# A change to a kernel

A Trainium2 kernel in raw Bass. Each change is traced through the code before it is run; then its result is given, and at the end why.

## The inputs

From the reference program:

~~~python
kernel_name = 'mk_prb_d1_jaxref_r8_880fde'
_drawn_inputs = setup_inputs
def setup_inputs(seed: int=0):
    np.random.seed(seed)
    _w = jnp.asarray
    def _L0_attn_setup():
        import jax, jax.numpy as jnp
        import numpy as np
        N_HEADS = 16
        D_HEAD = 128
        D_MODEL = 256
        MAXLEN = 256
        key = jax.random.key(seed)
        ks = jax.random.split(key, 9)
        b, t = (2, 256)
        hd = N_HEADS * D_HEAD
        init = 0.02
        return {'x': jax.random.normal(ks[0], (b, t, D_MODEL), dtype=jnp.float32), 'Wq': jax.random.normal(ks[1], (D_MODEL, hd), dtype=jnp.float32) * init, 'bq': jnp.zeros((hd,), dtype=jnp.float32), 'Wk': jax.random.normal(ks[2], (D_MODEL, hd), dtype=jnp.float32) * init, 'bk': jnp.zeros((hd,), dtype=jnp.float32), 'Wv': jax.random.normal(ks[3], (D_MODEL, hd), dtype=jnp.float32) * init, 'bv': jnp.zeros((hd,), dtype=jnp.float32), 'Wo': jax.random.normal(ks[4], (hd, D_MODEL), dtype=jnp.float32) * init, 'bo': jnp.zeros((D_MODEL,), dtype=jnp.float32)}
    _L0_attn_in = _L0_attn_setup()
    def _L0_ffn_setup():
        import jax, jax.numpy as jnp
        import numpy as np
        TOPK = 6
        CAP = 128
        ROUTE_SCALE = 1.0
        key = jax.random.key(seed)
        k = jax.random.split(key, 6)
        B, T, C = (2, 256, 256)
        E, H, HS = (64, 32, 64)
        std = 0.01
        return {'x': jax.random.normal(k[0], (B, T, C), jnp.float32), 'w_gate': jax.random.normal(k[1], (C, E), jnp.float32) * std, 'w_shared_up': jax.random.normal(k[2], (C, 2 * HS), jnp.float32) * std, 'w_shared_down': jax.random.normal(k[3], (HS, C), jnp.float32) * std, 'w_up': jax.random.normal(k[4], (E, C, 2 * H), jnp.float32) * std, 'w_down': jax.random.normal(k[5], (E, H, C), jnp.float32) * std}
    _L0_ffn_in = _L0_ffn_setup()
    _d = {'L0_attn_x': _L0_attn_in['x'], 'L0_attn_Wq': _L0_attn_in['Wq'], 'L0_attn_bq': _L0_attn_in['bq'], 'L0_attn_Wk': _L0_attn_in['Wk'], 'L0_attn_bk': _L0_attn_in['bk'], 'L0_attn_Wv': _L0_attn_in['Wv'], 'L0_attn_bv': _L0_attn_in['bv'], 'L0_attn_Wo': _L0_attn_in['Wo'], 'L0_attn_bo': _L0_attn_in['bo'], 'L0_ffn_w_gate': _L0_ffn_in['w_gate'], 'L0_ffn_w_shared_up': _L0_ffn_in['w_shared_up'], 'L0_ffn_w_shared_down': _L0_ffn_in['w_shared_down'], 'L0_ffn_w_up': _L0_ffn_in['w_up'], 'L0_ffn_w_down': _L0_ffn_in['w_down']}
    _x0 = _d['L0_attn_x']
    _d['L0_attn_x'] = jax.random.normal(jax.random.fold_in(jax.random.key(seed), 1), (4, 1024, 256), dtype=_x0.dtype)
    del _x0
    return _d
def setup_inputs(seed=0):
    import zlib
    import numpy as np
    out = dict(_drawn_inputs(seed))
    spreads = {'L0_attn_bq': (0.0, 0.8),
     'L0_attn_bk': (0.0, 0.8),
     'L0_attn_bv': (0.0, 0.1),
     'L0_attn_bo': (0.0, 0.1)}
    factors = {'L0_attn_Wq': 8.0,
     'L0_attn_Wk': 8.0,
     'L0_ffn_w_gate': 8.0,
     'L0_ffn_w_shared_up': 8.0,
     'L0_ffn_w_shared_down': 8.0,
     'L0_ffn_w_up': 8.0,
     'L0_ffn_w_down': 8.0}
    for name, (base, spread) in spreads.items():
        noise = np.random.default_rng([zlib.crc32(name.encode()), seed]).standard_normal(out[name].shape)
        drawn = base * np.exp(spread * noise) if base else spread * noise
        out[name] = jnp.asarray(drawn.astype(out[name].dtype))
    for name, factor in factors.items():
        out[name] = (out[name] * factor).astype(out[name].dtype)
    return out
~~~

## The kernel

This version passes the check below. Parts that the changes do not touch are left out, as marked.

~~~python
from contextlib import ExitStack
import concourse.bass as bass
from concourse import mybir
F32 = mybir.dt.float32
BF16 = mybir.dt.bfloat16
F16 = mybir.dt.float16
RMAX = bass.bass_isa.ReduceOp.max
U32 = mybir.dt.uint32
ALU = mybir.AluOpType
ACT = mybir.ActivationFunctionType
AX = mybir.AxisListType
P = 128
# ... lines 13 to 20 left out
def causal_attention_with_moe(nc, x, Wq, bq, Wk, bk, Wv, bv, Wo, bo, w_gate, w_sup, w_sdown, w_up, w_down, out):
    B, T, C = x.shape
    HD = Wq.shape[1]
    D = 128
    H = HD // D
    SCALE = float(D) ** -0.5
    KC = C // P
    NT = B * T // P
    TB = T // P
    TPH = T // H
# ... lines 31 to 37 left out
    assert C == 256 and T == 1024 and H == 16 and E == 64 and EG * HE == P and H * D == HD
    xn_d = nc.dram_tensor("xn_rows", (P, TB, C), F32, kind="Internal").ap()
    xnT_d = nc.dram_tensor("xn_columns", (P, 2, KC, NT * P), F16, kind="Internal").ap()
# ... lines 41 to 44 left out
    with ExitStack() as ctx:
        def sb(name, shape, dt=F32):
            return ctx.enter_context(nc.sbuf_tensor(name, shape, dt))
        def sem(name):
            return ctx.enter_context(nc.semaphore(name))
# ... lines 50 to 55 left out
        wq = sb("wq", [P, 2, KC, HD], F16)
        wk = sb("wk", [P, 2, KC, HD], F16)
        wv = sb("wv", [P, 2, KC, HD], F16)
        wo = sb("wo", [P, 2, H, C], F16)
        bkT = sb("bkT", [P, H])
        bq_rows = sb("bq_rows", [P, D], F16)
        bq_pick = sb("bq_pick", [P, H], F16)
# ... lines 63 to 76 left out
        w_gs = sb("w_gs", [P, KC, E + 2 * HS])
# ... lines 78 to 103 left out
        xnt = bsb("xnt", [P, KC, 2 * P])
        gy = bsb("gy", [P, 2, 2 * HS])
        xnth = bsb("xnth", [P, 2, KC, 2 * P], F16)
# ... lines 107 to 155 left out
        bt_low = sem("bt_low")
        xt_stored = sem("xt_stored")
        bg_done = sem("bg_done")
        bg_copy = sem("bg_copy")
        bg_exp = sem("bg_exp")
        z_taken = sem("z_taken")
        top_step = sem("top_step")
        index_ready = sem("index_ready")
        chosen_ready = sem("chosen_ready")
        gate_step = sem("gate_step")
        sh_ready = sem("sh_ready")
        mask_step = sem("mask_step")
        bh_done = sem("bh_done")
        bh_copy = sem("bh_copy")
        bd_half = sem("bd_half")
        bd_done = sem("bd_done")
        bd_added = sem("bd_added")
        slot_step = sem("slot_step")
        base_step = sem("base_step")
        picked_ready = sem("picked_ready")
        slot_sum = sem("slot_sum")
        slot_ready = sem("slot_ready")
        wexp_ready = sem("wexp_ready")
# ... lines 179 to 185 stand in the diff
        q_low = sem("q_low")
        k_done = sem("k_done")
        k_high = sem("k_high")
        k_low = sem("k_low")
        v_done = sem("v_done")
        v_high = sem("v_high")
        v_low = sem("v_low")
        s_done = sem("s_done")
        s_max = sem("s_max")
        p_exp = sem("p_exp")
        p_high = sem("p_high")
        p_low = sem("p_low")
        pT_in = [sem(f"pT_in{n}") for n in range(5)]
        o_done = sem("o_done")
        o_high = sem("o_high")
        o_low = sem("o_low")
        y_done = sem("y_done")
        y_added = sem("y_added")
        r_step = sem("r_step")
        wmax_step = sem("wmax_step")
        bounds_ready = sem("bounds_ready")
        wscale_step = sem("wscale_step")
        scale_ready = sem("scale_ready")
        whigh = sem("whigh")
        wsplit = [sem(f"wsplit{n}") for n in range(4)]
        wload = [sem(f"wload{n}") for n in range(4)]
        scattered = [sem(f"scattered{n}") for n in range(6)]
        ex_in = [sem(f"ex_in{u}") for u in range(2)]
        eup_in = [sem(f"eup_in{u}") for u in range(2)]
        edn_in = [sem(f"edn_in{u}") for u in range(2)]
        et_done = sem("et_done")
        eta_ready = sem("eta_ready")
        etd_ready = sem("etd_ready")
        eu_done = sem("eu_done")
        eg_exp = sem("eg_exp")
        eh_step = sem("eh_step")
        eh_ready = sem("eh_ready")
        eht_done = sem("eht_done")
        eht_ready = sem("eht_ready")
        ed_done = sem("ed_done")
        eo_a = sem("eo_a")
        eo_d = sem("eo_d")
        eo_stored = sem("eo_stored")
        gathered = [sem(f"gathered{u}") for u in range(2)]
# ... lines 230 to 235 stand in the diff
        yscale = sb("yscale", [P, TB])
        yleast = sb("yleast", [P, 1])
        pro = ExitStack()
        stg = [pro.enter_context(nc.sbuf_tensor(f"stg{n}", [P, KC * HD], F32)) for n in (2, 1, 0)][::-1]
        xn0 = pro.enter_context(nc.sbuf_tensor("xn0", [P, TB, C], F32))
        pro.close()
        stg = [t[:] for t in stg] + [resid[:, 2 * TB:, :].rearrange("p t c -> p (t c)")]
        tmp = ExitStack()
        probT = tmp.enter_context(nc.sbuf_tensor("probT", [P, 40, 2 * P], F16))
        prob16 = tmp.enter_context(nc.sbuf_tensor("prob16", [P, 2 * 3 * T], F16))
        prob = tmp.enter_context(nc.sbuf_tensor("prob", [P, 3 * T], F32))
        vh = tmp.enter_context(nc.sbuf_tensor("vh", [P, 2, 2, TB * D], F16))
        kT = tmp.enter_context(nc.sbuf_tensor("kT", [P, 2, 2, T], F16))
        qT = tmp.enter_context(nc.sbuf_tensor("qT", [P, 2, 2, T], F16))
        oT = tmp.enter_context(nc.sbuf_tensor("oT", [P, 2, 2, 2 * P], F16))
        tmp.close()
        ex = sb("ex", [P, 2, EG, C])
        exT = sb("exT", [P, 2, EG, KC, P])
        eup = sb("eup", [P, 2, EG, KC, 2 * HE])
        edn = sb("edn", [P, 2, C])
        eg = sb("eg", [P, 2, EG, HE])
        eh = sb("eh", [P, 2, EG, HE])
        ehT = sb("ehT", [P, 2, P])
        eo = sb("eo", [P, 2, EG, C])
        W_IN = 16 * 5
        S_BANK = (0, 1, 2, 3, 0, 2, 0, 2)
        S_FREED = (-2, -2, -1, -1, 1, 3, 4, 5)
        P_AT = (0, 128, 384, 1152, 2048, 384, 1152, 2048)
        P_REUSE = (8, 8, 5, 5, 5, 3, 3, 3)
        P_SLOT = (0, 1, 2, 3, 4, 2, 3, 4)
        PT_AT = (0, 4, 12, 24)
        NC = TB // 2
        MIX_LAG = 12
        NP = NT // 2
        ROWS = 2 * NP
        SPLIT = ROWS + 2
        GATES = E + 2 * HS
        PASSES = ((0, 0), (0, 1), (1, 0))
        def even_part(i):
            return i // 2 if i % 2 == 0 and i < ROWS else -1
        def odd_part(i):
# ... lines 277 to 284 stand in the diff
            at = S_BANK[j] % 2 * 512
            return ps_s[:, S_BANK[j] // 2, at + lo:at + hi]
        def high_cols(j):
            return prob16[:, 2 * P_AT[j]:2 * P_AT[j] + 2 * (j + 1) * P].rearrange("p (r n k) -> p r n k", n=2, k=P)[:, :, 0, :]
        def low_cols(j):
            return prob16[:, 2 * P_AT[j]:2 * P_AT[j] + 2 * (j + 1) * P].rearrange("p (r n k) -> p r n k", n=2, k=P)[:, :, 1, :]
        def prob_cols(j):
            return prob[:, P_AT[j]:P_AT[j] + (j + 1) * P]
        block = ctx.enter_context(nc.Block())
        views = [Wq.rearrange("(k p) n -> p k n", p=P), Wk.rearrange("(k p) n -> p k n", p=P),
                 Wv.rearrange("(k p) n -> p k n", p=P), Wo.rearrange("(h d) c -> d h c", d=D)]
        @block.sync
        def _(sp):
            sp.dma_start(resid[:, 0:TB, :], x_v[:, 0:TB, :]).then_inc(x_in[0], 16)
            sp.wait_ge(bias_zero, 1)
            for n, b in enumerate((bq, bq, bk, bv)):
                sp.dma_start(bias_rows[32 * n:32 * n + H, :], b.rearrange("(m d) -> m d", d=D)).then_inc(bias_in, 16)
            for n in (0, 1, 3, 2):
                sp.dma_start(stg[n].rearrange("p (k n) -> p k n", k=(KC, KC, KC, H)[n]), views[n]).then_inc(wload[n], 16)
            sp.dma_start(cvec[:], bo.partition_broadcast(P)).then_inc(w_in, 16)
            sp.dma_start(w_gs[:, :, 0:E], w_gate.rearrange("(k p) n -> p k n", p=P)).then_inc(w_in, 16)
            sp.dma_start(w_gs[:, :, E:], w_sup.rearrange("(k p) n -> p k n", p=P)).then_inc(w_in, 16)
            for n in range(2):
                sp.dma_start(w_sd[n * HS:(n + 1) * HS, :], w_sdown).then_inc(w_in, 16)
            sp.dma_start(resid[:, TB:2 * TB, :], x_v[:, TB:2 * TB, :]).then_inc(x_in[1], 16)
            sp.wait_ge(xn0_ready, TB)
            sp.dma_start(xn_d, xn0[:]).then_inc(xn0_stored, 16)
            sp.wait_ge(const_ready, 1)
            zv = disp_d.rearrange("(n p r) c -> n p (r c)", p=P, r=4)
            for n in range(SLOTS // (4 * P)):
                sp.dma_start(zv[n], zeros[:, 0:4 * C]).then_inc(zero_stored, 16)
            sp.dma_start(eout_d[SLOTS:SLOTS + P, :], zeros[:, 0:C]).then_inc(zero_stored, 16)
            def load_rows(p):
                if p == 0:
                    sp.wait_ge(xn0_stored, 16)
                    sp.wait_ge(zero_stored, 16 * (SLOTS // (4 * P) + 1))
                if p == 3:
                    for n in range(2):
                        sp.wait_ge(scattered[n], 16 * TOPK)
                sp.dma_start(xn[:, p % 3, :, :], xn_d[:, 2 * p:2 * p + 2, :]).then_inc(xn_in[p % 2], 16)
            def store_columns(p):
# ... lines 326 to 338 stand in the diff
                    sp.wait_ge(wsplit[2], 1)
                sp.wait_ge(p_low, TB * i + j + 1)
                if j % 2 == 0 and m >= NC:
                    sp.wait_ge(o_done, m - NC + 1)
                at = PT_AT[j // 2]
                sp.dma_start_transpose(out=probT[:, at:at + 2 * (j + 1), (j % 2) * P:(j % 2 + 1) * P],
                                       in_=prob16[:, 2 * P_AT[j]:2 * P_AT[j] + 2 * (j + 1) * P]).then_inc(pT_in[P_SLOT[j]], 16)
            def store_out(b, lo, hi):
                sp.dma_start(out_v[:, b * TB + lo:b * TB + hi, :], resid[:, b * TB + lo:b * TB + hi, :]).then_inc(out_stored, 16)
            def attention(i0, i1):
                for i in range(i0, i1):
                    p = even_part(i)
                    if 0 <= p < NC:
                        load_rows(p)
                    for b in range(B - 1):
                        if i == SPLIT + (b + 1) * TB + 1:
                            sp.wait_ge(y_added, NC * H * (b + 1))
# ... lines 356 to 362 stand in the diff
                            store_columns(p)
            attention(0, SPLIT)
            for n in range(6):
                sp.wait_ge(scattered[n], 16 * TOPK * len(range(n, NT, 6)))
            sp.wait_ge(y_added, NC * SPLIT)
            rows_v = disp_d.rearrange("(g e p) c -> p g e c", e=EG, p=P)
            up_v = w_up.rearrange("e (k p) n -> p e k n", p=P)
            down_v = w_down.rearrange("(g e) h c -> (e h) g c", e=EG)
            def load_experts(g, first):
                for u in range(2):
                    if not first:
                        sp.wait_ge(et_done, 2 * g + u - 1)
                    sp.dma_start(ex[:, u, :, :], rows_v[:, bass.ds(2 * g + u, 1), :, :].rearrange("p a e c -> p (a e) c")).then_inc(ex_in[u], 16)
                for u in range(2):
                    if not first:
                        sp.wait_ge(eu_done, 2 * g + u - 1)
                    for e in range(EG):
                        sp.dma_start(eup[:, u, e, :, :], up_v[:, bass.ds((2 * g + u) * EG + e, 1), :, :].rearrange("p a k n -> p (a k) n")).then_inc(eup_in[u], 16)
                for u in range(2):
                    if not first:
                        sp.wait_ge(ed_done, 2 * g + u - 1)
                    sp.dma_start(edn[:, u, :], down_v[:, bass.ds(2 * g + u, 1), :].rearrange("p a c -> p (a c)")).then_inc(edn_in[u], 16)
            load_experts(0, True)
            with sp.Fori(1, E // EG // 2) as g:
                load_experts(g, False)
            attention(SPLIT, B * H)
            for c in range(NC):
                sp.wait_ge(y_added, NC * (B * H - 1) + c + 1)
                sp.wait_ge(mix_step, (TOPK + 1) * NT)
                store_out(B - 1, 2 * c, 2 * c + 2)
            sp.wait_ge(out_stored, 16 * (B - 1 + NC))
        @block.gpsimd
        def _(pool):
# ... lines 396 to 430 left out
            def add_chosen(p, n):
# ... lines 432 to 434 left out
                elif n == 1:
# ... lines 436 to 460 left out
            def attention(i0, i1, gathering):
                for i in range(i0, i1):
                    for j in range(TB):
                        low_probs(i, j)
                        if even_part(i) >= NC and j in (2, 3):
                            normalise(even_part(i), j - 2)
                        if odd_part(i) >= 0 and j == 2:
                            add_chosen(odd_part(i), 0)
                        if odd_part(i) >= 0 and j == 3:
                            add_chosen(odd_part(i), 1)
                            add_chosen(odd_part(i), 2)
                        if odd_part(i) >= 0 and j == TB - 2:
                            pick(odd_part(i))
# ... lines 474 to 480 left out
            pool.wait_ge(eo_stored, 16 * E // EG)
            attention(SPLIT, B * H, True)
        @block.tensor
        def _(pe):
            pe.wait_ge(const_ready, 5)
            pe.wait_ge(bias_in, 64)
            pe.transpose(ps_o[:, 0:P], bias_rows[:], ident[:]).then_inc(bias_done, 1)
            s_banks = [ps_s[:, n // 2, n % 2 * 512:(n % 2 + 1) * 512] for n in range(4)]
            for n in range(4):
                k, part = n % 2, n // 2
                for t in range(4):
                    pe.wait_ge(xn0_ready, 4 * part + t + 1)
                    mm = pe.transpose(s_banks[n][:, t * P:(t + 1) * P], xn0[:, 4 * part + t, k * P:(k + 1) * P], ident[:])
                mm.then_inc(xt0_done, 1)
            pe.wait_ge(bias_ready, 1)
            pe.wait_ge(wload[3], 16)
            for h in range(H):
                mm = pe.matmul(ps_y[:, 0:C], bvB[:, h, :], stg[3][:, h * C:(h + 1) * C], start=(h == 0), stop=(h == H - 1))
            mm.then_inc(cvec_done, 1)
            def project_q(i, half, fresh=False):
                h = i % H
                if i == 0 and half == 0:
# ... lines 503 to 514 stand in the diff
                    pe.wait_ge(bg_copy, even_part(i - 2) + 1)
                    pe.wait_ge(z_taken, even_part(i - 2) + 1)
                if i == 0 and half == 0:
                    pe.wait_ge(bq_step, 3)
                    pe.wait_ge(bias_taken, 2)
                pe.matmul(ps_t[:, half, :].rearrange("p (m t) -> p m t", t=TPH), bq_rows[:],
                          bq_pick[:, half * (H // 2):(half + 1) * (H // 2)].unsqueeze(2).to_broadcast([P, H // 2, TPH]),
                          start=True, stop=False)
                for m in range(half * (H // 2), (half + 1) * (H // 2)):
                    col = m % (H // 2) * TPH
# ... lines 525 to 539 stand in the diff
                if half == 1 and even_part(i - 1) >= 0:
                    pe.wait_ge(bt_copy, even_part(i - 1) + 1)
                    if even_part(i - 1) >= NC:
                        pe.wait_ge(bt_low, even_part(i - 1) - NC + 1)
                if half == 1 and odd_part(i - 1) >= 0:
                    pe.wait_ge(bh_copy, odd_part(i - 1) + 1)
                    pe.wait_ge(base_step, 2 * odd_part(i - 1) + 2)
                for n, (a, c) in enumerate(PASSES):
                    for k in range(KC):
                        mm = pe.matmul(ps_t[:, half, :], wk[:, a, k, h * D:(h + 1) * D],
                                       xT[:, c, k, half * 512:(half + 1) * 512], start=(n + k == 0), stop=(n + k == 3))
                mm.then_inc(k_done, 1)
            def project_v(i, half, more):
# ... lines 553 to 559 stand in the diff
                    if half == 0 and odd_part(i - 1) >= 0:
                        pe.wait_ge(bd_added, odd_part(i - 1) + 1)
                    if half == 0 and even_part(i - 1) >= 0:
                        pe.wait_ge(bg_copy, even_part(i - 1) + 1)
                        pe.wait_ge(z_taken, even_part(i - 1) + 1)
                for r in range(4):
                    tok = (4 * half + r) * P
                    for n, (a, c) in enumerate(PASSES):
                        for k in range(KC):
                            mm = pe.matmul(ps_t[:, half, r * D:(r + 1) * D], xT[:, a, k, tok:tok + P],
# ... lines 570 to 579 stand in the diff
                    pe.wait_ge(xn_in[p % 2], 16 * (p // 2 + 1))
                else:
                    pe.wait_ge(xn_norm, 2 * (p - NC) + 2)
                for k in range(KC):
                    for t in range(2):
                        mm = pe.transpose(ps_t[:, 1, (2 * k + t) * P:(2 * k + t + 1) * P], xn[:, p % 3, t, k * P:(k + 1) * P], ident[:])
                mm.then_inc(bt_done, 1)
            def gates(i, p):
                if p == 0:
                    pe.wait_ge(w_in, W_IN)
                pe.wait_ge(k_low, 2 * (i + 1) + 1)
                pe.wait_ge(bt_copy, p + 1)
                for t in range(2):
                    for k in range(KC):
                        mm = pe.matmul(ps_t[:, 0, t * GATES:(t + 1) * GATES], xnt[:, k, t * P:(t + 1) * P],
                                       w_gs[:, k, :], start=(k == 0), stop=(k == KC - 1))
                mm.then_inc(bg_done, 1)
            def count_slots(i, p):
                free_second_bank(i)
                pe.wait_ge(sh_ready, p + 1)
                pe.transpose(ps_t[:, 1, 0:P], sh[:].rearrange("p t h -> p (t h)"), ident[:])
                pe.wait_ge(mask_step, 3 * p + 3)
                flat = mask[:].rearrange("p t e -> p (t e)")
# ... lines 603 to 606 left out
            def shared_down(i, p):
                pe.wait_ge(k_low, 2 * (i + 1) + 1)
# ... lines 609 to 616 left out
            def scores(i, j):
                u, w = i % 2, (j + 1) * P
                if j == 0:
                    pe.wait_ge(q_low, 2 * i + 2)
                if j % 4 == 0:
                    pe.wait_ge(k_low, 2 * i + j // 4 + 1)
# ... lines 623 to 630 left out
            def values(i, c):
                u, m = i % 2, NC * i + c
                if c % 2 == 0:
                    pe.wait_ge(v_low, 2 * i + c // 2 + 1)
# ... lines 635 to 643 left out
                mm.then_inc(o_done, 1)
            def project_y(i, c):
                h, m = i % H, NC * i + c
                pe.wait_ge(o_low, m + 1)
                if m:
                    pe.wait_ge(y_added, m)
                else:
                    pe.wait_ge(cvec_ready, 1)
                    pe.wait_ge(wsplit[3], 1)
                for e in range(2):
                    for n, (a, s) in enumerate(PASSES):
                        mm = pe.matmul(ps_y[:, e * C:(e + 1) * C], oT[:, c % 2, a, e * P:(e + 1) * P], wo[:, s, h, :],
                                       start=(n == 0), stop=(n == 2))
                mm.then_inc(y_done, 1)
            def attention(i0, i1):
                project_q(i0, 0, True)
                project_q(i0, 1, True)
                project_k(i0, 0, True)
                project_k(i0, 1, True)
                for i in range(i0, i1):
                    old, more = i > i0, i < i1 - 1
                    scores(i, 0)
                    if old:
# ... lines 667 to 676 stand in the diff
                    if old:
# ... lines 678 to 689 stand in the diff
                        values(i - 1, 3)
                    scores(i, 5)
                    if more:
                        project_k(i + 1, 0)
                    if even_part(i) >= 0:
                        transpose_rows(i, even_part(i))
                    if odd_part(i) >= 0:
                        count_slots(i, odd_part(i))
                    scores(i, 6)
                    if old:
                        project_y(i - 1, 3)
                    values(i, 0)
                    scores(i, 7)
                    if even_part(i) >= 0:
                        gates(i, even_part(i))
                    if odd_part(i) >= 0:
                        shared_down(i, odd_part(i))
                    if more:
                        project_k(i + 1, 1)
                for c in range(NC):
                    project_y(i1 - 1, c)
                    if c < NC - 1:
                        values(i1 - 1, c + 1)
# ... lines 713 to 717 left out
            pe.wait_ge(y_added, NC * SPLIT)
            def experts(g, first):
                for u in range(2):
# ... lines 721 to 725 left out
                    for e in range(EG):
                        for k in range(KC):
                            mm = pe.transpose(ex_ps[u][e // 2][:, ((e % 2) * KC + k) * P:((e % 2) * KC + k + 1) * P],
                                              ex[:, u, e, k * P:(k + 1) * P], ident[:])
                    mm.then_inc(et_done, 1)
                for u in range(2):
# ... lines 732 to 735 left out
                    for e in range(EG):
                        for k in range(KC):
                            mm = pe.matmul(ps_t[:, u, e * 2 * HE:(e + 1) * 2 * HE], exT[:, u, e, k, :], eup[:, u, e, k, :],
                                           start=(k == 0), stop=(k == KC - 1))
# ... lines 740 to 757 left out
            attention(SPLIT, B * H)
        @block.scalar
        def _(act):
            act.wait_ge(var_ready, 1)
            nc.scalar.activation(rstd[:, 0:TB], var[:, 0:TB], ACT.Sqrt).then_inc(std_ready, 1)
            for n in range(4):
                k, part = n % 2, n // 2
                act.wait_ge(xt0_done, n + 1)
                nc.scalar.copy(xT[:, 0, k, part * 512:(part + 1) * 512], ps_s[:, n // 2, n % 2 * 512:(n % 2 + 1) * 512]).then_inc(xt0_high, 1)
# ... lines 767 to 787 left out
            def high_q(i, half):
                act.wait_ge(q_done, 2 * i + half + 1)
                nc.scalar.copy(head_order(qT[:, i % 2, 0, :], half),
                               ps_t[:, half, :].rearrange("p (m t) -> p t m", m=H // 2)).then_inc(q_high, 1)
            def high_v(i, half):
                act.wait_ge(v_done, 2 * i + half + 1)
                nc.scalar.copy(vh[:, i % 2, 0, half * 512:(half + 1) * 512], ps_t[:, half, :]).then_inc(v_high, 1)
            def high_o(i, c):
                m = NC * i + c
# ... lines 797 to 800 left out
            def copy_columns(p):
# ... lines 802 to 806 left out
                if p >= NC:
                    if p > NC:
                        act.wait_ge(xt_stored, 32 * (p - NC))
                    nc.scalar.copy(xnth[:, 0, :, :].rearrange("p k t -> p (k t)"), ps_t[:, 1, :]).then_inc(bt_high, 1)
            def copy_gates(p):
                act.wait_ge(bg_done, p + 1)
                if p:
                    act.wait_ge(slot_sum, p)
                src = ps_t[:, 0, 0:2 * GATES].rearrange("p (t n) -> p t n", t=2)
                nc.scalar.copy(gy[:], src[:, :, E:]).then_inc(bg_copy, 1)
            def exp_gates(p):
                act.wait_ge(bg_copy, p + 1)
                if p:
                    act.wait_ge(sh_ready, p)
                nc.scalar.activation(gexp[:], gy[:, :, HS:], ACT.Exp, scale=-1.0).then_inc(bg_exp, 1)
            def exp_plus_one(p):
                act.wait_ge(bg_exp, 2 * p + 1)
                nc.scalar.activation(gexp[:], gexp[:], ACT.Identity, bias=one_col[:]).then_inc(bg_exp, 1)
            def copy_shared(p):
                act.wait_ge(bh_done, p + 1)
                if p:
                    act.wait_ge(bd_done, p)
                nc.scalar.copy(hsT[:], ps_t[:, 1, 0:P]).then_inc(bh_copy, 1)
            def attention(i0, i1):
                high_q(i0, 0)
                high_q(i0, 1)
# ... lines 833 to 839 stand in the diff
                    if old:
                        high_probs(i - 1, 7)
                    softmax_exp(i, 0)
                    if i == 0:
                        high_weights(2)
                    if i == 1:
                        act.wait_ge(wsplit[3], 1)
                        act.wait_ge(cvec_done, 1)
                        for b in range(2, B):
                            act.dma_start(resid[:, b * TB:(b + 1) * TB, :], x_v[:, b * TB:(b + 1) * TB, :]).then_inc(x_in[2], 16)
                    if i == TB - 1:
                        act.wait_ge(var_ready, 2)
                        nc.scalar.activation(rstd[:, TB:], var[:, TB:], ACT.Sqrt).then_inc(std_ready, 1)
                    if odd_part(i) >= 0:
                        exp_gates(odd_part(i))
                    if old:
                        high_o(i - 1, 1)
                    if odd_part(i) >= 0:
# ... lines 858 to 870 stand in the diff
                        high_weights(3)
                    if old:
# ... lines 873 to 886 stand in the diff
                    high_probs(i, 4)
                    softmax_exp(i, 5)
                    if more:
                        high_k(i + 1, 0)
                    if even_part(i) >= 0:
                        copy_columns(even_part(i))
                    if odd_part(i) >= 0:
                        copy_shared(odd_part(i))
                    high_probs(i, 5)
                    high_o(i, 0)
                    softmax_exp(i, 6)
                    high_probs(i, 6)
                    softmax_exp(i, 7)
                high_probs(i1 - 1, 7)
                for c in range(1, NC):
                    high_o(i1 - 1, c)
            attention(0, SPLIT)
            act.wait_ge(top_step, 4 * NP)
            act.wait_ge(slot_sum, NP)
            nc.scalar.activation(wexp[:], v8all[:, :, 0:TOPK], ACT.Exp, scale=-1.0).then_inc(wexp_ready, 1)
            def experts(g, first):
                for u in range(2):
# ... lines 909 to 936 left out
            attention(SPLIT, B * H)
        @block.vector
        def _(dve):
# ... lines 940 to 945 left out
            def moments(n, cols):
# ... lines 947 to 950 left out
                elif n == 1:
                    ln(V.tensor_scalar(mean[:, cols], mean[:, cols], 0.5, None, ALU.mult))
                elif n == 2:
                    ln(V.tensor_tensor(tmp_a[:, cols], me[:, cols], mo[:, cols], ALU.subtract))
                elif n == 3:
                    ln(V.tensor_tensor(tmp_a[:, cols], tmp_a[:, cols], tmp_a[:, cols], ALU.mult))
                elif n == 4:
                    ln(V.tensor_tensor(tmp_b[:, cols], se[:, cols], so[:, cols], ALU.add))
                elif n == 5:
                    ln(V.scalar_tensor_tensor(tmp_b[:, cols], tmp_a[:, cols], C / 4.0, tmp_b[:, cols], ALU.mult, ALU.add))
                elif n == 6:
                    V.tensor_scalar(var[:, cols], tmp_b[:, cols], 1.0 / C, EPS, ALU.mult, ALU.add).then_inc(var_ready, 1)
            def inverse_std(n, cols):
# ... lines 964 to 967 left out
                elif n == 1:
                    ln(V.tensor_tensor(tmp_a[:, cols], tmp_a[:, cols], var[:, cols], ALU.mult))
                elif n == 2:
                    ln(V.tensor_tensor(tmp_a[:, cols], tmp_a[:, cols], rstd[:, cols], ALU.add))
                elif n == 3:
                    ln(V.tensor_scalar(tmp_a[:, cols], tmp_a[:, cols], 0.5, None, ALU.mult))
                elif n == 4:
# ... lines 975 to 1042 left out
            for n in range(4):
# ... lines 1044 to 1046 left out
                V.tensor_tensor(xT[:, 1, k, cols], ps_s[:, n // 2, n % 2 * 512:(n % 2 + 1) * 512], xT[:, 0, k, cols],
# ... lines 1048 to 1066 left out
            def later_stats(i):
# ... lines 1068 to 1070 left out
                elif i == 2:
# ... lines 1072 to 1075 left out
                elif i == 6:
# ... lines 1077 to 1084 left out
            def low_columns(p):
                dve.wait_ge(bt_high, p - NC + 1)
# ... lines 1087 to 1112 left out
            def shared_hidden(p, n):
# ... lines 1114 to 1116 left out
                elif n == 1:
# ... lines 1118 to 1152 left out
            def low_q(i, half):
                dve.wait_ge(q_high, 2 * i + half + 1)
                V.tensor_tensor(head_order(qT[:, i % 2, 1, :], half), ps_t[:, half, :].rearrange("p (m t) -> p t m", m=H // 2),
                                head_order(qT[:, i % 2, 0, :], half), ALU.subtract).then_inc(q_low, 1)
            def low_k(i, half):
                dve.wait_ge(k_high, 2 * i + half + 1)
                cols = slice(half * 512, (half + 1) * 512)
                V.scalar_tensor_tensor(kT[:, i % 2, 1, cols], ps_t[:, half, :], bkT[:, i % H:i % H + 1], kT[:, i % 2, 0, cols],
                                       ALU.add, ALU.subtract).then_inc(k_low, 1)
            def low_v(i, half):
                dve.wait_ge(v_high, 2 * i + half + 1)
                cols = slice(half * 512, (half + 1) * 512)
                V.tensor_tensor(vh[:, i % 2, 1, cols], ps_t[:, half, :], vh[:, i % 2, 0, cols], ALU.subtract).then_inc(v_low, 1)
# ... lines 1166 to 1172 left out
            def invert_sums(i):
                dve.wait_ge(p_exp, TB * (i + 1))
                if i:
                    dve.wait_ge(y_added, NC * i)
# ... lines 1177 to 1180 left out
            def low_o(i, c):
                dve.wait_ge(o_high, NC * i + c + 1)
                V.scalar_tensor_tensor(oT[:, c % 2, 1, :], ps_o[:, 0:2 * P], O_SHIFT, oT[:, c % 2, 0, :],
                                       ALU.mult, ALU.subtract).then_inc(o_low, 1)
            def add_y(i, c, mixed=0):
                dve.wait_ge(y_done, NC * i + c + 1)
# ... lines 1187 to 1198 left out
            def mix(t, k, added):
                if k == 0:
                    dve.wait_ge(gathered[t % 2], 16 * TOPK * (t // 2 + 1))
                if t + k:
                    dve.wait_ge(mix_step, (TOPK + 1) * t + k)
                dve.wait_ge(y_added, added)
                if k < TOPK:
                    V.scalar_tensor_tensor(out=resid[:, t, :], in0=got[:, t % 2, k, :], scalar=gate_w[:, t, k:k + 1], in1=resid[:, t, :],
                                           op0=ALU.mult, op1=ALU.add).then_inc(mix_step, 1)
                else:
                    V.tensor_tensor(resid[:, t, :], resid[:, t, :], cvec[:], ALU.add).then_inc(mix_step, 1)
            def attention(i0, i1, mixing):
                low_q(i0, 0)
                low_q(i0, 1)
                low_k(i0, 0)
                if i0 == 0:
                    weight_scales(1)
                    bank_scales(1)
                for i in range(i0, i1):
                    old, more = i > i0, i < i1 - 1
                    def mix_at(j):
                        n = TB * (i - i0) + j - MIX_LAG
                        if mixing and 0 <= n < NT * (TOPK + 1):
# ... lines 1222 to 1228 stand in the diff
                    if late >= 0:
                        add_shared(late, NC * (i - 1))
                    low_k(i, 1)
                    if old:
                        invert_sums(i - 1)
                        scale_of_y(i - 1)
                        add_y(i - 1, 0, mixed(-1))
                        low_o(i - 1, 1)
                    block_max(i, 1)
                    mix_at(0)
                    mix_at(1)
                    if odd >= 0:
# ... lines 1241 to 1253 stand in the diff
                    if odd >= 0:
                        top_indices(odd)
                        choose(odd)
                    block_max(i, 2)
                    if odd >= 0:
                        shared_hidden(odd, 0)
                    if old:
                        low_o(i - 1, 2)
                        add_y(i - 1, 1, mixed(2))
                    block_max(i, 3)
                    mix_at(3)
                    mix_at(4)
                    if odd >= 0:
# ... lines 1267 to 1278 stand in the diff
                        low_weights(3)
                    block_max(i, 4)
                    if old:
                        add_y(i - 1, 2, mixed(4))
                        low_o(i - 1, 3)
                    block_max(i, 5)
                    mix_at(5)
                    mix_at(6)
                    if more:
                        low_k(i + 1, 0)
                    if even >= NC:
                        low_columns(even)
                    if odd >= 0:
                        expert_slots(odd)
                    block_max(i, 6)
                    if odd >= 0:
                        overflow(odd)
                    if old:
                        add_y(i - 1, 3, mixed(6))
                    low_o(i, 0)
                    block_max(i, 7)
                    mix_at(7)
                i = i1 - 1
                invert_sums(i)
                scale_of_y(i)
                for c in range(NC):
                    add_y(i, c)
                    if c < NC - 1:
# ... lines 1307 to 1350 left out
            attention(SPLIT, B * H, True)
# ... lines 1352 to 1369 left out
~~~

## The check

Each version is built for the chip and then run in the instruction-level simulator with its race detector on. The run must end, and the outputs must be finite and agree with the reference within bounds. A version can fail by a data race, a semaphore race, a deadlock, NaN or inf, wrong values, a read of memory that it has not written, or a refusal by the build. The simulator fills memory that was never written with NaN and refuses most reads of bytes that still belong to an earlier tile.

## Change 1, to the kernel above

~~~diff
--- before.py
+++ after.py
@@ -179,7 +179,7 @@
         weight_step = sem("weight_step")
         weight_ready = sem("weight_ready")
         xT_head = sem("xT_head")
-        xT_in = sem("xT_in")
+        xT_in = [sem(f"xT_in{n}") for n in range(2)]
         q_done = sem("q_done")
         bq_step = sem("bq_step")
         q_high = sem("q_high")
@@ -230,6 +230,7 @@
         mix_step = sem("mix_step")
         out_stored = sem("out_stored")
         xT = sb("xT", [P, 2, KC, T], F16)
+        xT_first = sb("xT_first", [P, 2, KC, TPH], F16)
         nmax = sb("nmax", [P, TB])
         rsum = sb("rsum", [P, 2, TB])
         rinv = sb("rinv", [P, TB])
@@ -277,8 +278,6 @@
             return i // 2 if i % 2 == 1 and i < ROWS else -1
         def late_part(i):
             return i // 2 - 1 if i % 2 == 0 and 2 <= i <= ROWS else -1
-        def turn(i, more):
-            return more and i % H == H - 1
         def p_uses(i, j):
             return i if j < 2 else 2 * i + (j > 4)
         def s_cols(j, lo, hi):
@@ -326,13 +325,15 @@
                 sp.wait_ge(bt_low, p - NC + 1)
                 for n in range(2):
                     sp.dma_start(xnT_d[:, n, :, 2 * p * P:2 * (p + 1) * P], xnth[:, n, :, :]).then_inc(xt_stored, 16)
+            def load_first(b):
+                sp.wait_ge(xt_stored, 32 * NC * b)
+                sp.wait_ge(q_done, 2 * H * (b - 1) + 2)
+                sp.dma_start(xT_first[:], xnT_d[:, :, :, b * T:b * T + TPH]).then_inc(xT_head, 16)
             def load_xT(b):
-                sp.wait_ge(xt_stored, 32 * NC * b)
                 sp.wait_ge(v_done, 2 * H * b)
-                for n in range(2):
-                    sp.dma_start(xT[:, n, :, 0:TPH], xnT_d[:, n, :, b * T:b * T + TPH]).then_inc(xT_head, 16)
-                for n in range(2):
-                    sp.dma_start(xT[:, n, :, TPH:], xnT_d[:, n, :, b * T + TPH:(b + 1) * T]).then_inc(xT_in, 16)
+                for r in range(2):
+                    for n in range(2):
+                        sp.dma_start(xT[:, n, :, r * 512:(r + 1) * 512], xnT_d[:, n, :, b * T + r * 512:b * T + (r + 1) * 512]).then_inc(xT_in[r], 16)
             def transpose_probs(i, j):
                 m = NC * i + j // 2
                 if i + j == 0:
@@ -356,7 +357,9 @@
                             sp.wait_ge(mix_step, (TOPK + 1) * TB * (b + 1))
                             store_out(b, 0, TB)
                     for j in range(TB):
-                        if j == 1 and turn(i, i < B * H - 1):
+                        if j == 0 and i % H == H - 2 and i < B * H - 2:
+                            load_first(i // H + 1)
+                        if j == 2 and i % H == H - 1 and i < B * H - 1:
                             load_xT(i // H + 1)
                         transpose_probs(i, j)
                         if j == 5 and p >= NC:
@@ -503,12 +506,9 @@
                     pe.wait_ge(xt0_low, 4)
                     pe.wait_ge(wsplit[0], 1)
                 elif h == 0 and half == 0:
-                    pe.wait_ge(xT_head, 32 * (i // H))
+                    pe.wait_ge(xT_head, 16 * (i // H))
                 if not fresh:
-                    if h == 0:
-                        pe.wait_ge(v_low, 2 * i - 1 + half)
-                    else:
-                        pe.wait_ge(k_low, 2 * i - 1 + half)
+                    pe.wait_ge(k_low, 2 * i - 1 + half)
                 if half == 0 and odd_part(i - 2) >= 0:
                     pe.wait_ge(bd_added, odd_part(i - 2) + 1)
                 if half == 0 and even_part(i - 2) >= 0:
@@ -525,15 +525,15 @@
                     for n, (a, c) in enumerate(PASSES):
                         for k in range(KC):
                             mm = pe.matmul(ps_t[:, half, col:col + TPH], wq[:, a, k, m * D:(m + 1) * D],
-                                           xT[:, c, k, h * TPH:(h + 1) * TPH], start=False, stop=(n + k == 3 and m % (H // 2) == H // 2 - 1))
+                                           xT_first[:, c, k, :] if i and h == 0 else xT[:, c, k, h * TPH:(h + 1) * TPH], start=False, stop=(n + k == 3 and m % (H // 2) == H // 2 - 1))
                 mm.then_inc(q_done, 1)
             def project_k(i, half, fresh=False):
                 h = i % H
                 if i == 0 and half == 0:
                     pe.wait_ge(wsplit[1], 1)
-                elif h == 0 and half == 0:
-                    pe.wait_ge(xT_in, 32 * (i // H))
-                if fresh or h == 0:
+                elif i and h == 0:
+                    pe.wait_ge(xT_in[half], 32 * (i // H))
+                if fresh:
                     pe.wait_ge(q_low, 2 * i + half + 1)
                 else:
                     pe.wait_ge(v_low, 2 * i - 1 + half)
@@ -553,7 +553,7 @@
                 h = i % H
                 if i == 0 and half == 0:
                     pe.wait_ge(wsplit[2], 1)
-                if more and not turn(i, more):
+                if more:
                     pe.wait_ge(q_low, 2 * i + half + 3)
                 else:
                     pe.wait_ge(k_low, 2 * i + half + 1)
@@ -570,10 +570,7 @@
                                            wv[:, c, k, h * D:(h + 1) * D], start=(n + k == 0), stop=(n + k == 3))
                 mm.then_inc(v_done, 1)
             def free_second_bank(i):
-                if turn(i, True):
-                    pe.wait_ge(q_low, 2 * i + 4)
-                else:
-                    pe.wait_ge(v_low, 2 * i + 2)
+                pe.wait_ge(v_low, 2 * i + 2)
             def transpose_rows(i, p):
                 free_second_bank(i)
                 if p < NC:
@@ -667,10 +664,7 @@
                         project_y(i - 1, 0)
                         values(i - 1, 1)
                     scores(i, 1)
-                    if turn(i, more):
-                        project_v(i, 0, more)
-                        project_v(i, 1, more)
-                    elif more:
+                    if more:
                         project_q(i + 1, 0)
                         project_q(i + 1, 1)
                     scores(i, 2)
@@ -678,12 +672,8 @@
                         project_y(i - 1, 1)
                         values(i - 1, 2)
                     scores(i, 3)
-                    if turn(i, more):
-                        project_q(i + 1, 0)
-                        project_q(i + 1, 1)
-                    else:
-                        project_v(i, 0, more)
-                        project_v(i, 1, more)
+                    project_v(i, 0, more)
+                    project_v(i, 1, more)
                     scores(i, 4)
                     if old:
                         project_y(i - 1, 2)
@@ -833,7 +823,6 @@
                 high_k(i0, 0)
                 for i in range(i0, i1):
                     old, more = i > i0, i < i1 - 1
-                    swap = turn(i, more)
                     if odd_part(i) >= 0:
                         copy_gates(odd_part(i))
                     high_k(i, 1)
@@ -858,13 +847,10 @@
                         exp_plus_one(odd_part(i))
                     high_probs(i, 0)
                     softmax_exp(i, 1)
-                    if swap:
-                        high_v(i, 0)
-                        high_v(i, 1)
-                    elif more:
+                    if more:
                         high_q(i + 1, 0)
                     high_probs(i, 1)
-                    if more and not swap:
+                    if more:
                         high_q(i + 1, 1)
                     softmax_exp(i, 2)
                     if i == 0:
@@ -873,14 +859,9 @@
                         high_o(i - 1, 2)
                     high_probs(i, 2)
                     softmax_exp(i, 3)
-                    if not swap:
-                        high_v(i, 0)
-                        high_v(i, 1)
-                    else:
-                        high_q(i + 1, 0)
+                    high_v(i, 0)
+                    high_v(i, 1)
                     high_probs(i, 3)
-                    if swap:
-                        high_q(i + 1, 1)
                     softmax_exp(i, 4)
                     if old:
                         high_o(i - 1, 3)
@@ -1222,7 +1203,7 @@
                             mix(n // (TOPK + 1), n % (TOPK + 1), NC * (i - 1) + (1, 1, 1, 2, 2, 3, 3, 4)[j])
                     def mixed(j):
                         return max(0, min(NT * (TOPK + 1), TB * (i - i0) + j - MIX_LAG + 1)) if mixing else 0
-                    swap, even, odd, late = turn(i, more), even_part(i), odd_part(i), late_part(i)
+                    even, odd, late = even_part(i), odd_part(i), late_part(i)
                     block_max(i, 0)
                     if odd >= 0:
                         take_logits(odd)
@@ -1241,13 +1222,10 @@
                         top_values(odd)
                     if i0 == 0 and i < TB:
                         later_stats(i)
-                    if swap:
-                        low_v(i, 0)
-                        low_v(i, 1)
-                    elif more:
+                    if more:
                         low_q(i + 1, 0)
                     mix_at(2)
-                    if more and not swap:
+                    if more:
                         low_q(i + 1, 1)
                     if late >= 0:
                         slot_indices(late)
@@ -1267,12 +1245,8 @@
                         shared_hidden(odd, 1)
                     if i == 0:
                         low_weights(2)
-                    if swap:
-                        low_q(i + 1, 0)
-                        low_q(i + 1, 1)
-                    else:
-                        low_v(i, 0)
-                        low_v(i, 1)
+                    low_v(i, 0)
+                    low_v(i, 1)
                     if odd >= 0:
                         shared_hidden(odd, 2)
                     if i == 0:
~~~

### Trace

1. The diff, hunk by hunk.
 - `xT_in` becomes a list of two semaphores.
 - A new SBUF tensor `xT_first [P, 2, KC, TPH]` in F16 is added.
 - `turn` is dropped.
 - On the sync queue, `load_first(b)` is new. It waits on `xt_stored` and `q_done`, writes `xT_first` and increments `xT_head`. `load_xT(b)` loads two 512-column halves, each with its own `xT_in[r]`.
 - The call sites move: `load_first` to `j == 0` of `i % H == H - 2`, and `load_xT` to `j == 2` of `i % H == H - 1`.
 - `project_q` waits `xT_head` at 16 per batch, waits on `k_low` whenever it is not `fresh`, and reads `xT_first` for a new batch.
 - `project_k` waits `xT_in[half]` and then `v_low`.
 - `project_v` and `free_second_bank` lose their swapped cases.
 - The tensor, scalar and vector `attention` loops lose the swapped order of Q and V at a batch's last head.

2. Constants. T = 1024, so TB = 8, and NC = TB // 2 = 4. H = 16 and TPH = 64. `setup_inputs` gives B = 4, so NT = 32, NP = 16, ROWS = 32 and SPLIT = 34. `xT_first` takes 2·2·64·2 = 512 bytes per partition. The total cannot be formed from the printed lines, and the growth is small. One more semaphore is declared.

3. Bank order in `ps_t`. Does every head now run Q(i+1), V(i), K(i+1) with each handover covered?
 - Q(i+1) waits `k_low, 2 * i - 1 + half` evaluated at i+1, which is 2i+1+half, so K(i) of that half has been read out.
 - V(i) waits `q_low, 2 * i + half + 3`, which is Q(i+1) of that half.
 - K(i+1) waits `v_low` at 2i+1+half, which is V(i) of that half.
 - At i = 15 these are k_low 31/32, q_low 33/34 and v_low 31/32.
 - The scalar and vector loops issue `high_q`/`low_q` of i+1 before `high_v`/`low_v` of i, and then `high_k`/`low_k` of i+1. That is the same order as PE, so the chain closes.
 - `free_second_bank` waits v_low 2i+2, both halves of V(i), and is called after `project_v(i)`. That also closes.

4. Overwrite of `xT`. `load_xT(1)` waits `v_done, 2 * H * b` = 32, which is V of head 15 finished. K of head 15 precedes it on PE, and the Trainium skill's TensorE page states that matmuls start and complete in program order. Q of head 16 reads `xT_first` instead. No reader of the old columns remains.

5. Reading the new `xT`. For half 0 of head 16, PE waits `xT_in[0]` at 32, which is two DMAs of 16. Half 1 waits `xT_in[1]` at 32. V reads come after both K waits. At b = 2 the value 64 cannot be met early, because the b = 2 loads are issued after v_done 64, past the earlier waits. K before V on PE also covers the V reads.

6. Overwrite of `xT_first`. `load_first(2)` waits `q_done` at 2·16·1+2 = 34, which is both halves of Q at i = 16, its only reader until then. `load_first(1)` waits at 2, met by Q of i = 0. One DMA gives 16 on `xT_head` per batch, matching `16 * (i // H)`. The write precedes the first read by that semaphore. The destination is contiguous, and in the source n steps KC times the step of k, so those two dimensions can fold into one.

7. Source columns of `load_first(1)`. Which stores must be complete? The wait is `sp.wait_ge(xt_stored, 32 * NC * b)` = 128. Each `store_columns(p)` issues two DMAs of 16, so 32 per p. Batch 1 is columns 1024 to 2047, and p covers 256·p to 256·p+255, hence p = 4, 5, 6, 7. All four stores must be complete to reach 128.

8. When is p = 7 stored? In the sync `attention`, `p = even_part(i)` is i // 2 for even i < 32. Stores come under `if j == 5 and p >= NC:`:
 - i = 8, p = 4: 32.
 - i = 10, p = 5: 64.
 - i = 12, p = 6: 96.
 - i = 14, p = 7, at j = 5: 128.

9. When does the new wait stand? The call is `if j == 0 and i % H == H - 2 and i < B * H - 2: load_first(i // H + 1)`. The first match is i = 14, j = 0, calling `load_first(1)`. At that point the sync queue has issued stores for p = 4, 5 and 6 only, so `xt_stored` can be at most 96. The queue waits for 128. The store that would supply the last 32 stands in the same queue, at j = 5 of the same i, behind this wait.

10. Can anything else raise `xt_stored`? Its printed increments are only those two DMAs. The scalar engine's `xt_stored, 32 * (p - NC)` before it rewrites `xnth` counts exactly 32 per p, so another contributor would break that count. Does the old code show the same cycle? Its wait of 128 was reached at i = 15, j = 1, after the store of i = 14, j = 5, so it could be met. The move one head earlier is what puts the wait in front of its own producer.

11. Consequence. The sync engine stops before `transpose_probs(14, 0)`, so `probT` for head 14 is never loaded. The printed `project_y`, scalar and vector stages of that head depend on the values from it, and the loads of `xT_first` and `xT` never issue. PE's `xT_head` wait of 16 at head 16 could not be met either. No timing changes this: the wait and its producer are in one instruction stream.

12. Weighing. The handovers of `ps_t`, `xT` and `xT_first` close by count. The wait at i = 14, j = 0 needs 128 while at most 96 can have arrived, on every schedule. Batches 0's earlier heads run normally before it. The forecast is a hang with the sync queue blocked on `xt_stored`.

Verdict before the run: it deadlocks (chance of passing: 3 in 100).

### Result

The version deadlocked.

~~~text
DeadlockException: Deadlock detected!
simulate(): machine quiescent with 8 timeline(s) still parked — deadlock:
  Core 0: SP waits for an instruction of its own.
  The program has branches, so an instruction said to be still to come may never run.
  Core 0: SP is stuck at I-383 (EventSemaphore, just before kernel.py:331): xt_stored (Sem131) is 96 and must be >= 128. SP I-401 (DMACopy, kernel.py:327) would add 16, but comes 11 instructions after this wait, on the same engine; 17 more instructions would add to it.
  Core 0: PL is stuck at I-2146 (TensorTensor, kernel.py:425): p_high (Sem171) is 117 and must be >= 118. ACT I-26746 (TensorCopy, kernel.py:771) would add 1, but ACT is stuck at it; 394 more instructions would add to it.
  Core 0: PE is stuck at I-9317 (EventSemaphore, just before kernel.py:639): pT_in0 (Sem173) is 224 and must be >= 240. SP I-387 (DmaTransposeAnt, kernel.py:345) would add 16, but comes 3 instructions after I-383, where SP is stuck; 49 more instructions would add to it.
  Core 0: ACT is stuck at I-26746 (TensorCopy, kernel.py:771): pT_in2 (Sem175) is 448 and must be >= 464. SP I-392 (DmaTransposeAnt, kernel.py:345) would add 16, but comes 6 instructions after I-383, where SP is stuck; 99 more instructions would add to it.
  Core 0: DVE is stuck at I-31529 (TensorScalarPtr, kernel.py:1164): o_high (Sem179) is 56 and must be >= 57. ACT I-26749 (Activation, kernel.py:790) would add 1, but comes 2 instructions after I-26746, where ACT is stuck; 199 more instructions w
~~~

## Trying a fix

Step 9 found it: SP is parked at `xt_stored` 96 of 128, and the missing 16s come from I-401 and its partner in `store_columns(7)`, at `j == 5` of i = 14. `load_first(1)` must follow that store yet precede head 15; `j == 6` does both.

~~~diff
--- before.py
+++ after.py
@@ -358,5 +358,5 @@
                             store_out(b, 0, TB)
                     for j in range(TB):
-                        if j == 0 and i % H == H - 2 and i < B * H - 2:
+                        if j == 6 and i % H == H - 2 and i < B * H - 2:
                             load_first(i // H + 1)
                         if j == 2 and i % H == H - 1 and i < B * H - 1:
~~~

At i = 14, `j == 6`, all eight stores are issued, so 128 can arrive; `q_done` 2 is long met. Q(16) gets `xT_first`, then V(15) lets `load_xT(1)` go before `transpose_probs(15, 2)`, which V(15) does not need. Later batches find their stores done, each ordered behind the previous through `xnth`. The risk is a second cycle at head 15, through left-out waits on `probT` or `prob16`, now that Q and V are no longer swapped; the printed order speaks against it. Chance of passing: 88 in 100.

The patched version passed the check.

The run confirms that the moved call ends the deadlock and that no second fault appears; it was not run on a chip. The patch cures the fault and keeps the change, giving up only the earlier start at `j == 0`. "all eight stores are issued" should read four stores, eight DMAs. "yet precede head 15" is too strict: `xT_head` is first needed by Q(16), after `scores(15, 1)`.

## Why change 1 failed

The rule, from the code and the message, is that an engine cannot pass a wait whose remaining increments stand later in its own stream. Before the change the same wait opened `load_xT`, and its place at `j == 1` of i = 15, after the last store of batch 1, protected it. A chip would hang too (not run): the sequencer would block at the same wait.

The trace in hindsight. The forecast was right, and steps 7 to 9 decided it. Step 11 also holds, since SP's blocked transposes starve PE and ACT. Step 10's "Its printed increments are only those two DMAs" agrees with the 17 further instructions beside I-401: two DMAs for each of 12 stores make 24, of which 6 had run, leaving 18. Step 2 left the space total open, and the run shows that the build accepted the kernel. The pass of the patched version agrees with the handovers that steps 3 to 6 closed by count.

To carry over. When a counted wait is moved earlier in one engine's stream, count the increments issued before its new place, and look for the missing ones later in that same stream.
